# A change to a kernel

A Trainium2 kernel in Tile for eight cores. Each change is traced through the code before it is run; then its result is given, and at the end why.

## The inputs

From the reference program:

~~~python
kernel_name = 'mk_adj_preln_d1_adj_r2_1c4a02'
_drawn_inputs = setup_float32
def setup_float32(seed: int=0):
    np.random.seed(seed)
    _w = jnp.asarray
    def _rec_inputs():
        import jax
        import jax.numpy as jnp
        _gk = jax.random.key(0)
        x = 7.22e-05 + 1 * jax.random.normal(jax.random.fold_in(_gk, 1), (16, 512, 512), jnp.float32)
        _a = jax.random.bernoulli(jax.random.fold_in(_gk, 2), 0.03125, (16, 512, 512))
        _a = jnp.logical_or(_a, jnp.swapaxes(_a, -1, -2))
        _a = jnp.logical_or(_a, jnp.eye(512, dtype=bool))
        _af = _a.astype(jnp.float32)
        _af = _af * jax.random.uniform(jax.random.fold_in(_gk, 3), (16, 512, 512), jnp.float32, 0.05, 4.42607)
        adj = _af
        return (x, adj)
    x, adj = _rec_inputs()
    def _L0_gnn_setup():
        import jax, jax.numpy as jnp
        import numpy as np
        NUM_HEADS = 16
        key = jax.random.key(0)
        ks = jax.random.split(key, 7)
        B, N, D = (16, 256, 512)
        return {'x': jax.random.normal(ks[0], (B, N, D), dtype=jnp.float32), 'spatial_encoding': jax.random.normal(ks[1], (B, N, N), dtype=jnp.float32), 'edge_encoding': jax.random.normal(ks[2], (B, N, N), dtype=jnp.float32), 'Wq': jax.random.normal(ks[3], (D, D), dtype=jnp.float32) * D ** (-0.5), 'Wk': jax.random.normal(ks[4], (D, D), dtype=jnp.float32) * D ** (-0.5), 'Wv': jax.random.normal(ks[5], (D, D), dtype=jnp.float32) * D ** (-0.5), 'Wo': jax.random.normal(ks[6], (D, D), dtype=jnp.float32) * D ** (-0.5)}
    _L0_gnn_all = _L0_gnn_setup()
    _L0_gnn_in = {k: v for k, v in _L0_gnn_all.items() if k in ('Wq', 'Wk', 'Wv', 'Wo')}
    del _L0_gnn_all
    return {'x': x, 'adj': adj, 'L0_gnn_Wq': _L0_gnn_in['Wq'], 'L0_gnn_Wk': _L0_gnn_in['Wk'], 'L0_gnn_Wv': _L0_gnn_in['Wv'], 'L0_gnn_Wo': _L0_gnn_in['Wo']}
def setup_float32(seed=0):
    import zlib
    import numpy as np
    out = dict(_drawn_inputs(seed))
    spreads = {}
    factors = {'L0_gnn_Wq': 3.249, 'L0_gnn_Wk': 3.203}
    for name, (base, spread) in spreads.items():
        noise = np.random.default_rng([zlib.crc32(name.encode()), seed]).standard_normal(out[name].shape)
        drawn = base * np.exp(spread * noise) if base else spread * noise
        out[name] = jnp.asarray(drawn.astype(out[name].dtype))
    for name, factor in factors.items():
        out[name] = (out[name] * factor).astype(out[name].dtype)
    return out
def setup_inputs():
    return {k: jnp.asarray(v).astype(jnp.bfloat16) for k, v in setup_float32(0).items()}
~~~

## The kernel

This version passes the check below.

~~~python
import concourse.bass as bass
import concourse.mybir as mybir
import concourse.tile as tile
from concourse.libnrt import (
    PhysicalAddress,
    get_dma_mask_from_physical,
    logical_to_physical_core_id,
)
BF = mybir.dt.bfloat16
F32 = mybir.dt.float32
AF = mybir.ActivationFunctionType
ALU = mybir.AluOpType
ENG = mybir.EngineType
NB = 2
N = 512
D = 512
T = 4
G = 4
HPG = 4
HD = 32
SCALE = float(D) ** -0.5
EPS = 1e-5
def input_shard_spec():
    ax = ("core_a", "core_b", "hbm")
    return {"x": (ax, None, None), "adj": (ax, None, None)}
def kernel(tc, ins, outs):
    nc = tc.nc
    out = outs[0]
    x, adj = ins["x"], ins["adj"]
    wins = {k: ins["L0_gnn_W" + k] for k in "qkvo"}
    with (
        tc.sbuf_pool(name="const", bufs=1) as cp,
        tc.sbuf_pool(name="work", bufs=2) as wp,
        tc.psum_pool(name="ps", bufs=3) as ps,
    ):
        ident = cp.tile([128, 128], BF, name="ident")
        nc.gpsimd.memset(ident[:], 1.0)
        nc.gpsimd.affine_select(
            out=ident[:], in_=ident[:], compare_op=ALU.is_equal, fill=0.0,
            base=0, pattern=[[-1, 128]], channel_multiplier=1,
        )
        epst = cp.tile([128, 1], F32, name="epst")
        nc.gpsimd.memset(epst[:], EPS)
        chunks = [(0, 0, 4), (1, 0, 2), (1, 2, 2)]
        recv = [cp.tile([128, 7, L * D], BF, name=f"recv{i}") for i, (_, _, L) in enumerate(chunks)]
        xs = [cp.tile([128, T, D], BF, name=f"xs{b}") for b in range(NB)]
        an = [cp.tile([128, T, N], BF, name=f"an{b}") for b in range(NB)]
        wn = {k: cp.tile([128, 4, D], BF, name=f"wn_{k}", tag="wn", bufs=3) for k in "qkvo"}
        wt = {k: cp.tile([128, 4, D], BF, name=f"wt_{k}") for k in "qkvo"}
        def load_x(b, ts, eng):
            eng.dma_start(
                out=xs[b][:, ts, :], in_=x[b].rearrange("(p t) d -> p t d", t=T)[:, ts, :]
            )
        def load_w(k, cs, eng):
            eng.dma_start(
                out=wn[k][:, cs, :], in_=wins[k].rearrange("(c p) d -> p c d", p=128)[:, cs, :]
            )
        def load_adj(b, eng):
            eng.dma_start(out=an[b][:], in_=adj[b].rearrange("(p t) m -> p t m", t=T))
        load_x(0, slice(0, 1), nc.sync)
        load_x(0, slice(1, 2), nc.scalar)
        load_x(0, slice(2, 3), nc.sync)
        load_x(0, slice(3, 4), nc.scalar)
        load_w("q", slice(0, 1), nc.sync)
        load_w("k", slice(0, 1), nc.scalar)
        load_adj(0, nc.sync)
        load_w("q", slice(1, 4), nc.sync)
        load_w("k", slice(1, 4), nc.sync)
        load_w("v", slice(0, 4), nc.sync)
        load_x(1, slice(0, 4), nc.sync)
        load_adj(1, nc.sync)
        load_w("o", slice(0, 4), nc.sync)
        va = [cp.tile([128, T, 16, HD + 1], BF, name=f"va{b}") for b in range(NB)]
        for b in range(NB):
            nc.gpsimd.memset(va[b][:, :, :, HD:HD + 1], 1.0)
        hT = [cp.tile([128, 4, N], BF, name=f"hT{b}", tag="hy", bufs=3) for b in range(NB)]
        ET = [cp.tile([128, T, N], BF, name=f"ET{b}") for b in range(NB)]
        qT = [[cp.tile([128, N], BF, name=f"qT{b}{g}") for g in range(G)] for b in range(NB)]
        kT = [[cp.tile([128, N], BF, name=f"kT{b}{g}") for g in range(G)] for b in range(NB)]
        osb = [cp.tile([128, T, D], BF, name=f"osb{b}") for b in range(NB)]
        oT = [[cp.tile([128, N], BF, name=f"oT{b}{g}") for g in range(G)] for b in range(NB)]
        ysb = [cp.tile([128, T, D], BF, name=f"y{b}", tag="hy", bufs=3) for b in range(NB)]
        def m_tile(dt=F32):
            return ps.tile([128, 2048 // mybir.dt.size(dt)], dt, name="m", tag="m", bufs=2)
        def transpose_n(srcs):
            pt = m_tile(BF)
            for i, s in enumerate(srcs):
                nc.tensor.transpose(pt[:, i * 128:(i + 1) * 128], s, ident[:])
            n = len(srcs)
            return pt[:, :n * 128].rearrange("p (a b) -> p a b", a=n)
        def evac(dst, src, on_act):
            with tc.high_priority():
                if on_act:
                    nc.scalar.copy(dst, src)
                else:
                    nc.vector.tensor_copy(dst, src)
        def w_t(k, eb, on_act=True):
            pt = transpose_n([wn[k][:, eb, dk * 128:(dk + 1) * 128] for dk in range(4)])
            evac(wt[k][:, :, eb * 128:(eb + 1) * 128], pt, on_act)
        xh = [None, None]
        def layernorm(b):
            xh[b] = wp.tile([128, T, D], BF, name="xh", tag="xh", bufs=1)
            st = wp.tile([128, T, 6], F32, name="st")
            mv = wp.tile([128, T, 2], F32, name="mv")
            ln = wp.tile([128, T], F32, name="ln")
            rs = wp.tile([128, T], F32, name="rs")
            for t in range(T):
                nc.vector.bn_stats(st[:, t, :], xs[b][:, t, :])
            for t in range(T):
                nc.vector.bn_aggr(mv[:, t, :], st[:, t, :])
            nc.scalar.activation(ln[:], mv[:, :, 1], AF.Ln, bias=epst[:])
            nc.scalar.activation(rs[:], ln[:], AF.Exp, scale=-0.5)
            for t in range(T):
                nc.vector.tensor_scalar(
                    xh[b][:, t, :], xs[b][:, t, :], mv[:, t, 0:1], rs[:, t:t + 1],
                    ALU.subtract, ALU.mult,
                )
        def h_t(b, t):
            pt = transpose_n([xh[b][:, t, dk * 128:(dk + 1) * 128] for dk in range(4)])
            with tc.high_priority():
                nc.vector.tensor_scalar(hT[b][:, :, t * 128:(t + 1) * 128], pt, 0.0, None, ALU.max)
        def adj_t(b, t):
            cols = an[b][:].rearrange("p t (q u) -> p t u q", u=T)
            pt = transpose_n([cols[:, tt, t, :] for tt in range(T)])
            with tc.high_priority():
                nc.scalar.activation(
                    ET[b][:, t, :].rearrange("p (a c) -> p a c", a=4), pt, AF.Exp, scale=2.0
                )
        def qk(k, b, g):
            dst = (qT if k == "q" else kT)[b][g]
            pm = m_tile()
            for dk in range(4):
                nc.tensor.matmul(
                    pm[:], lhsT=wt[k][:, dk, g * 128:(g + 1) * 128], rhs=hT[b][:, dk, :],
                    start=dk == 0, stop=dk == 3,
                )
            with tc.high_priority():
                if k == "q":
                    nc.vector.tensor_scalar(dst[:], pm[:], SCALE, None, ALU.mult)
                else:
                    nc.vector.tensor_copy(dst[:], pm[:])
        def v_proj(b, t):
            pm = m_tile()
            for dk in range(4):
                nc.tensor.matmul(
                    pm[:], lhsT=hT[b][:, dk, t * 128:(t + 1) * 128], rhs=wt["v"][:, dk, :],
                    start=dk == 0, stop=dk == 3,
                )
            evac(va[b][:, t, :, :HD], pm[:].rearrange("p (h d) -> p h d", d=HD), True)
        Ps = {}
        def visit(b, g, t0, L, u):
            W = 128 * L
            per = 512 // W
            P = wp.tile([128, HPG, per, W], BF, name="P", tag="P", bufs=10)
            Ps[b, g, t0, u] = P
            S = [ps.tile([128, 2, 512], F32, name="S", tag="S", bufs=3) for _ in range(2)]
            with tc.high_priority():
                for i in range(per):
                    mt = u * per + i
                    for h4 in range(HPG):
                        r = slice(h4 * HD, (h4 + 1) * HD)
                        nc.tensor.matmul(
                            S[h4 // 2][:, h4 % 2, i * W:(i + 1) * W],
                            lhsT=kT[b][g][r, mt * 128:(mt + 1) * 128],
                            rhs=qT[b][g][r, t0 * 128:t0 * 128 + W],
                            start=True, stop=True, tile_position=(h4 * HD, 0),
                        )
                for pair in range(2):
                    nc.scalar.activation(
                        P[:, 2 * pair:2 * pair + 2, :, :],
                        S[pair][:].rearrange("p j (i w) -> p j i w", w=W), AF.Exp,
                    )
        def bias(b, g, t0, L, u):
            W = 128 * L
            per = 512 // W
            P = Ps[b, g, t0, u]
            e = ET[b][:, u * per:(u + 1) * per, t0 * 128:t0 * 128 + W]
            nc.vector.tensor_tensor(
                P[:], P[:], e.unsqueeze(1).to_broadcast([128, HPG, per, W]), ALU.mult
            )
        def pv(b, g, t0, L, pair):
            per = 4 // L
            om = m_tile()
            ov = om[:, :L * 2 * (HD + 1)].rearrange("p (l j c) -> p l j c", l=L, j=2)
            for l in range(L):
                for j in range(2):
                    h4 = pair * 2 + j
                    for mt in range(T):
                        nc.tensor.matmul(
                            ov[:, l, j, :],
                            lhsT=Ps[b, g, t0, mt // per][:, h4, mt % per, l * 128:(l + 1) * 128],
                            rhs=va[b][:, mt, g * HPG + h4, :],
                            start=mt == 0, stop=mt == T - 1,
                        )
            rec = wp.tile([128, L, 2, 1], F32, name="rec", tag="rec", bufs=4)
            h0 = (g * HPG + pair * 2) * HD
            with tc.high_priority():
                nc.vector.reciprocal(rec[:], ov[:, :, :, HD:HD + 1])
                nc.vector.tensor_tensor(
                    osb[b][:, t0:t0 + L, h0:h0 + 2 * HD].rearrange("p l (j c) -> p l j c", j=2),
                    ov[:, :, :, :HD], rec[:].to_broadcast([128, L, 2, HD]), ALU.mult,
                )
        def o_t(b, g, t0, L):
            pt = transpose_n([osb[b][:, t0 + l, g * 128:(g + 1) * 128] for l in range(L)])
            with tc.high_priority():
                nc.vector.tensor_copy(
                    oT[b][g][:, t0 * 128:(t0 + L) * 128].rearrange("p (a c) -> p a c", a=L), pt
                )
        def out_proj(b, t):
            pm = m_tile()
            for g in range(G):
                nc.tensor.matmul(
                    pm[:], lhsT=oT[b][g][:, t * 128:(t + 1) * 128], rhs=wt["o"][:, g, :],
                    start=g == 0, stop=g == G - 1,
                )
            with tc.high_priority():
                nc.vector.tensor_tensor(ysb[b][:, t, :], pm[:], xs[b][:, t, :], ALU.add)
        with tc.collective(
            replica_groups=[list(range(8))], shared_outs=[r[:] for r in recv], sems=len(chunks)
        ) as cc:
            def exchange(ci):
                b, t0, L = chunks[ci]
                mine = ysb[b][:, t0:t0 + L, :].rearrange("p t d -> p (t d)")
                for arm in tc.SwitchCoreId([ENG.Pool, ENG.SP], n=128):
                    lead = arm.logical - arm.logical % 8
                    root = logical_to_physical_core_id(lead, arm.node_id_4)
                    if arm.logical == lead:
                        total = 0
                        for r in range(1, 8):
                            other = logical_to_physical_core_id(lead + r, arm.node_id_4)
                            total += bin(get_dma_mask_from_physical(other, root)).count("1")
                        rows = out.rearrange("(r b) (p t) d -> r b p t d", b=NB, t=T)
                        nc.sync.dma_start(
                            out=rows[0, b, :, t0:t0 + L, :], in_=ysb[b][:, t0:t0 + L, :]
                        )
                        if ci == 0:
                            cc.wait_entry_barrier(synchronizes=[])
                        cc.wait_inc(cc.sems[ci], total, acquire=[recv[ci][:]])
                        for r in range(1, 8):
                            nc.sync.dma_start(
                                out=rows[r, b, :, t0:t0 + L, :],
                                in_=recv[ci][:, r - 1, :].rearrange("p (t d) -> p t d", t=L),
                            )
                    else:
                        pa = PhysicalAddress.from_phys(root, node_id=arm.node_id_4)
                        cc.remote_dma(
                            recv[ci][:, arm.logical - lead - 1, :], mine,
                            remote_sem=cc.sems[ci], pid=pa.pnc, routing_id=pa.rid,
                            dma_engine_mask=get_dma_mask_from_physical(int(arm) % 128, root),
                        )
            fill = {
                0: [("at", 0, 0), ("at", 0, 1), ("wt", "q", 1), ("wt", "k", 1)],
                1: [("at", 0, 2), ("at", 0, 3), ("q", 0, 1)],
                2: [("k", 0, 1), ("wt", "v", 0), ("wt", "v", 1)],
                3: [("wt", "v", 2), ("wt", "v", 3), ("v", 0, 0)],
                4: [("v", 0, 1), ("wt", "q", 2), ("wt", "k", 2)],
                5: [("v", 0, 2), ("v", 0, 3)],
                6: [("pv", 0, 0, 0, 4, 0), ("q", 0, 2)],
                7: [("pv", 0, 0, 0, 4, 1), ("k", 0, 2), ("ot", 0, 0, 0, 4)],
                8: [("wt", "q", 3), ("wt", "k", 3), ("ln", 1)],
                9: [("pv", 0, 1, 0, 4, 0), ("q", 0, 3)],
                10: [("pv", 0, 1, 0, 4, 1), ("k", 0, 3), ("ot", 0, 1, 0, 4)],
                11: [("ht", 1, 0), ("ht", 1, 1), ("at", 1, 0), ("at", 1, 1)],
                12: [("ht", 1, 2), ("ht", 1, 3), ("at", 1, 2), ("at", 1, 3)],
                13: [("pv", 0, 2, 0, 4, 0), ("pv", 0, 2, 0, 4, 1)],
                14: [("q", 1, 0), ("wt", "o", 0), ("wt", "o", 1), ("ot", 0, 2, 0, 4)],
                15: [("k", 1, 0), ("wt", "o", 2), ("wt", "o", 3)],
                16: [("q", 1, 1), ("v", 1, 0)],
                17: [("k", 1, 1), ("pv", 0, 3, 0, 4, 0)],
                18: [("q", 1, 2), ("pv", 0, 3, 0, 4, 1)],
                19: [("k", 1, 2), ("ot", 0, 3, 0, 4), ("v", 1, 1)],
                20: [("q", 1, 3), ("v", 1, 2)],
                21: [("k", 1, 3), ("v", 1, 3)],
                22: [("op", 0, 0), ("pv", 1, 0, 0, 2, 0), ("pv", 1, 0, 0, 2, 1)],
                23: [("op", 0, 1), ("op", 0, 2), ("ot", 1, 0, 0, 2)],
                24: [("op", 0, 3), ("ex", 0), ("pv", 1, 1, 0, 2, 0), ("pv", 1, 1, 0, 2, 1)],
                25: [("pv", 1, 2, 0, 2, 0), ("pv", 1, 2, 0, 2, 1), ("ot", 1, 1, 0, 2)],
                26: [("pv", 1, 3, 0, 2, 0), ("pv", 1, 3, 0, 2, 1), ("ot", 1, 2, 0, 2)],
                27: [("ot", 1, 3, 0, 2), ("op", 1, 0)],
                28: [("op", 1, 1), ("ex", 1), ("pv", 1, 0, 2, 2, 0), ("pv", 1, 0, 2, 2, 1)],
                29: [("ot", 1, 0, 2, 2)],
                30: [("pv", 1, 1, 2, 2, 0), ("pv", 1, 1, 2, 2, 1)],
                31: [("ot", 1, 1, 2, 2)],
                32: [("pv", 1, 2, 2, 2, 0), ("pv", 1, 2, 2, 2, 1),
                     ("ot", 1, 2, 2, 2), ("pv", 1, 3, 2, 2, 0), ("pv", 1, 3, 2, 2, 1),
                     ("ot", 1, 3, 2, 2), ("op", 1, 2), ("op", 1, 3), ("ex", 2)],
            }
            ops = {
                "wt": w_t, "at": adj_t, "ht": h_t, "v": v_proj, "pv": pv, "ot": o_t,
                "op": out_proj, "ex": exchange, "ln": layernorm,
                "q": lambda b, g: qk("q", b, g), "k": lambda b, g: qk("k", b, g),
            }
            visits = [(0, g, 0, 4, u) for g in range(G) for u in range(4)]
            visits += [(1, g, t0, 2, u) for t0 in (0, 2) for g in range(G) for u in range(2)]
            with tc.manual_schedule(engines={ENG.PE}):
                warm = m_tile()
                for _ in range(40):
                    nc.tensor.matmul(warm[:, :128], lhsT=ident[:], rhs=ident[:], start=True, stop=True)
                w_t("q", 0)
                w_t("k", 0)
                layernorm(0)
                for t in range(T):
                    h_t(0, t)
                qk("q", 0, 0)
                qk("k", 0, 0)
                for i, v in enumerate(visits):
                    visit(*v)
                    for f in fill[i]:
                        ops[f[0]](*f[1:])
                    bias(*v)
                for f in fill[32]:
                    ops[f[0]](*f[1:])
~~~

## The check

Each version is built for the chip and then run in the instruction-level simulator with its race detector on. The run must end, and the outputs must be finite and agree with the reference within bounds. A version can fail by a data race, a semaphore race, a deadlock, NaN or inf, wrong values, a read of memory that it has not written, or a refusal by the build. The simulator fills memory that was never written with NaN and refuses most reads of bytes that still belong to an earlier tile. Tile gives a tile its slot at its first write; tiles of one tag take their slots in the order in which the code first writes them, while other ready work may be reordered; a deadlock over slots is found when the kernel is built.

## Change 1, to the kernel above

~~~diff
--- before.py
+++ after.py
@@ -39,9 +39,9 @@
             out=ident[:], in_=ident[:], compare_op=ALU.is_equal, fill=0.0,
             base=0, pattern=[[-1, 128]], channel_multiplier=1,
         )
-        epst = cp.tile([128, 1], F32, name="epst")
-        nc.gpsimd.memset(epst[:], EPS)
-        chunks = [(0, 0, 4), (1, 0, 2), (1, 2, 2)]
+        epsn = cp.tile([128, 1], F32, name="epsn")
+        nc.gpsimd.memset(epsn[:], -0.5)
+        chunks = [(0, 0, 4), (1, 0, 2), (1, 2, 1), (1, 3, 1)]
         recv = [cp.tile([128, 7, L * D], BF, name=f"recv{i}") for i, (_, _, L) in enumerate(chunks)]
         xs = [cp.tile([128, T, D], BF, name=f"xs{b}") for b in range(NB)]
         an = [cp.tile([128, T, N], BF, name=f"an{b}") for b in range(NB)]
@@ -94,7 +94,7 @@
                     nc.scalar.copy(dst, src)
                 else:
                     nc.vector.tensor_copy(dst, src)
-        def w_t(k, eb, on_act=True):
+        def w_t(k, eb, on_act=False):
             pt = transpose_n([wn[k][:, eb, dk * 128:(dk + 1) * 128] for dk in range(4)])
             evac(wt[k][:, :, eb * 128:(eb + 1) * 128], pt, on_act)
         xh = [None, None]
@@ -102,14 +102,17 @@
             xh[b] = wp.tile([128, T, D], BF, name="xh", tag="xh", bufs=1)
             st = wp.tile([128, T, 6], F32, name="st")
             mv = wp.tile([128, T, 2], F32, name="mv")
-            ln = wp.tile([128, T], F32, name="ln")
+            ve = wp.tile([128, T], F32, name="ve")
             rs = wp.tile([128, T], F32, name="rs")
             for t in range(T):
                 nc.vector.bn_stats(st[:, t, :], xs[b][:, t, :])
-            for t in range(T):
                 nc.vector.bn_aggr(mv[:, t, :], st[:, t, :])
-            nc.scalar.activation(ln[:], mv[:, :, 1], AF.Ln, bias=epst[:])
-            nc.scalar.activation(rs[:], ln[:], AF.Exp, scale=-0.5)
+                if t % 2 == 1:
+                    h = slice(t - 1, t + 1)
+                    nc.vector.tensor_scalar(ve[:, h], mv[:, h, 1], EPS, None, ALU.add)
+                    nc.gpsimd.tensor_tensor(
+                        rs[:, h], ve[:, h], epsn[:].to_broadcast([128, 2]), ALU.pow
+                    )
             for t in range(T):
                 nc.vector.tensor_scalar(
                     xh[b][:, t, :], xs[b][:, t, :], mv[:, t, 0:1], rs[:, t:t + 1],
@@ -136,9 +139,9 @@
                 )
             with tc.high_priority():
                 if k == "q":
-                    nc.vector.tensor_scalar(dst[:], pm[:], SCALE, None, ALU.mult)
+                    nc.scalar.mul(dst[:], pm[:], SCALE)
                 else:
-                    nc.vector.tensor_copy(dst[:], pm[:])
+                    nc.scalar.copy(dst[:], pm[:])
         def v_proj(b, t):
             pm = m_tile()
             for dk in range(4):
@@ -147,58 +150,67 @@
                     start=dk == 0, stop=dk == 3,
                 )
             evac(va[b][:, t, :, :HD], pm[:].rearrange("p (h d) -> p h d", d=HD), True)
-        Ps = {}
-        def visit(b, g, t0, L, u):
-            W = 128 * L
-            per = 512 // W
-            P = wp.tile([128, HPG, per, W], BF, name="P", tag="P", bufs=10)
-            Ps[b, g, t0, u] = P
-            S = [ps.tile([128, 2, 512], F32, name="S", tag="S", bufs=3) for _ in range(2)]
-            with tc.high_priority():
-                for i in range(per):
-                    mt = u * per + i
-                    for h4 in range(HPG):
+        NV = 32
+        RING = 9
+        ring = cp.tile([128, 4 * RING, 512], BF, name="ring")
+        visits = [(0, g, 0, 4, u) for g in range(G) for u in range(4)]
+        visits += [(1, g, t0, L, u) for t0, L in ((0, 2), (2, 1), (3, 1)) for g in range(G)
+                   for u in range(L)]
+        slot = {}
+        for i, v in enumerate(visits):
+            slot[v] = (i % RING) * 4
+        def triple(k):
+            S = ps.tile([128, 3, 512], F32, name="S", tag="S", bufs=2)
+            units = range(3 * k, min(3 * k + 3, 4 * NV))
+            with tc.high_priority():
+                for i in range(4):
+                    for n, un in enumerate(units):
+                        b, g, t0, L, u = visits[un // 4]
+                        h4, W = un % 4, 128 * L
+                        per = 512 // W
+                        if i >= per:
+                            continue
+                        mt = u * per + i
                         r = slice(h4 * HD, (h4 + 1) * HD)
                         nc.tensor.matmul(
-                            S[h4 // 2][:, h4 % 2, i * W:(i + 1) * W],
+                            S[:, n, i * W:(i + 1) * W],
                             lhsT=kT[b][g][r, mt * 128:(mt + 1) * 128],
                             rhs=qT[b][g][r, t0 * 128:t0 * 128 + W],
                             start=True, stop=True, tile_position=(h4 * HD, 0),
                         )
-                for pair in range(2):
-                    nc.scalar.activation(
-                        P[:, 2 * pair:2 * pair + 2, :, :],
-                        S[pair][:].rearrange("p j (i w) -> p j i w", w=W), AF.Exp,
-                    )
+                s0, n = (3 * k) % (4 * RING), len(units)
+                nc.scalar.activation(ring[:, s0:s0 + n, :], S[:, :n, :], AF.Exp)
         def bias(b, g, t0, L, u):
             W = 128 * L
             per = 512 // W
-            P = Ps[b, g, t0, u]
+            s0 = slot[b, g, t0, L, u]
+            P = ring[:, s0:s0 + 4, :].rearrange("p h (i w) -> p h i w", w=W)
             e = ET[b][:, u * per:(u + 1) * per, t0 * 128:t0 * 128 + W]
             nc.vector.tensor_tensor(
-                P[:], P[:], e.unsqueeze(1).to_broadcast([128, HPG, per, W]), ALU.mult
+                P, P, e.unsqueeze(1).to_broadcast([128, HPG, per, W]), ALU.mult
             )
-        def pv(b, g, t0, L, pair):
+        def pv(b, g, t0, L, h0, nh):
             per = 4 // L
             om = m_tile()
-            ov = om[:, :L * 2 * (HD + 1)].rearrange("p (l j c) -> p l j c", l=L, j=2)
+            ov = om[:, :L * nh * (HD + 1)].rearrange("p (l j c) -> p l j c", l=L, j=nh)
             for l in range(L):
-                for j in range(2):
-                    h4 = pair * 2 + j
+                for j in range(nh):
                     for mt in range(T):
+                        s0 = slot[b, g, t0, L, mt // per] + h0 + j
+                        w0 = (mt % per) * 128 * L + l * 128
                         nc.tensor.matmul(
                             ov[:, l, j, :],
-                            lhsT=Ps[b, g, t0, mt // per][:, h4, mt % per, l * 128:(l + 1) * 128],
-                            rhs=va[b][:, mt, g * HPG + h4, :],
+                            lhsT=ring[:, s0, w0:w0 + 128],
+                            rhs=va[b][:, mt, g * HPG + h0 + j, :],
                             start=mt == 0, stop=mt == T - 1,
                         )
-            rec = wp.tile([128, L, 2, 1], F32, name="rec", tag="rec", bufs=4)
-            h0 = (g * HPG + pair * 2) * HD
+            rec = wp.tile([128, L, nh, 1], F32, name="rec", tag="rec", bufs=4)
+            c0 = (g * HPG + h0) * HD
             with tc.high_priority():
                 nc.vector.reciprocal(rec[:], ov[:, :, :, HD:HD + 1])
                 nc.vector.tensor_tensor(
-                    osb[b][:, t0:t0 + L, h0:h0 + 2 * HD].rearrange("p l (j c) -> p l j c", j=2),
-                    ov[:, :, :, :HD], rec[:].to_broadcast([128, L, 2, HD]), ALU.mult,
+                    osb[b][:, t0:t0 + L, c0:c0 + nh * HD].rearrange("p l (j c) -> p l j c", j=nh),
+                    ov[:, :, :, :HD], rec[:].to_broadcast([128, L, nh, HD]), ALU.mult,
                 )
         def o_t(b, g, t0, L):
             pt = transpose_n([osb[b][:, t0 + l, g * 128:(g + 1) * 128] for l in range(L)])
@@ -255,43 +267,41 @@
                 3: [("wt", "v", 2), ("wt", "v", 3), ("v", 0, 0)],
                 4: [("v", 0, 1), ("wt", "q", 2), ("wt", "k", 2)],
                 5: [("v", 0, 2), ("v", 0, 3)],
-                6: [("pv", 0, 0, 0, 4, 0), ("q", 0, 2)],
-                7: [("pv", 0, 0, 0, 4, 1), ("k", 0, 2), ("ot", 0, 0, 0, 4)],
-                8: [("wt", "q", 3), ("wt", "k", 3), ("ln", 1)],
-                9: [("pv", 0, 1, 0, 4, 0), ("q", 0, 3)],
-                10: [("pv", 0, 1, 0, 4, 1), ("k", 0, 3), ("ot", 0, 1, 0, 4)],
-                11: [("ht", 1, 0), ("ht", 1, 1), ("at", 1, 0), ("at", 1, 1)],
+                6: [("pv", 0, 0, 0, 4, 0, 2), ("q", 0, 2)],
+                7: [("pv", 0, 0, 0, 4, 2, 2), ("k", 0, 2)],
+                8: [("wt", "q", 3), ("wt", "k", 3), ("ln", 1), ("ot", 0, 0, 0, 4)],
+                9: [("pv", 0, 1, 0, 4, 0, 2), ("q", 0, 3)],
+                10: [("pv", 0, 1, 0, 4, 2, 2), ("k", 0, 3)],
+                11: [("ht", 1, 0), ("ht", 1, 1), ("at", 1, 0), ("at", 1, 1), ("ot", 0, 1, 0, 4)],
                 12: [("ht", 1, 2), ("ht", 1, 3), ("at", 1, 2), ("at", 1, 3)],
-                13: [("pv", 0, 2, 0, 4, 0), ("pv", 0, 2, 0, 4, 1)],
-                14: [("q", 1, 0), ("wt", "o", 0), ("wt", "o", 1), ("ot", 0, 2, 0, 4)],
-                15: [("k", 1, 0), ("wt", "o", 2), ("wt", "o", 3)],
-                16: [("q", 1, 1), ("v", 1, 0)],
-                17: [("k", 1, 1), ("pv", 0, 3, 0, 4, 0)],
-                18: [("q", 1, 2), ("pv", 0, 3, 0, 4, 1)],
-                19: [("k", 1, 2), ("ot", 0, 3, 0, 4), ("v", 1, 1)],
-                20: [("q", 1, 3), ("v", 1, 2)],
-                21: [("k", 1, 3), ("v", 1, 3)],
-                22: [("op", 0, 0), ("pv", 1, 0, 0, 2, 0), ("pv", 1, 0, 0, 2, 1)],
-                23: [("op", 0, 1), ("op", 0, 2), ("ot", 1, 0, 0, 2)],
-                24: [("op", 0, 3), ("ex", 0), ("pv", 1, 1, 0, 2, 0), ("pv", 1, 1, 0, 2, 1)],
-                25: [("pv", 1, 2, 0, 2, 0), ("pv", 1, 2, 0, 2, 1), ("ot", 1, 1, 0, 2)],
-                26: [("pv", 1, 3, 0, 2, 0), ("pv", 1, 3, 0, 2, 1), ("ot", 1, 2, 0, 2)],
-                27: [("ot", 1, 3, 0, 2), ("op", 1, 0)],
-                28: [("op", 1, 1), ("ex", 1), ("pv", 1, 0, 2, 2, 0), ("pv", 1, 0, 2, 2, 1)],
-                29: [("ot", 1, 0, 2, 2)],
-                30: [("pv", 1, 1, 2, 2, 0), ("pv", 1, 1, 2, 2, 1)],
-                31: [("ot", 1, 1, 2, 2)],
-                32: [("pv", 1, 2, 2, 2, 0), ("pv", 1, 2, 2, 2, 1),
-                     ("ot", 1, 2, 2, 2), ("pv", 1, 3, 2, 2, 0), ("pv", 1, 3, 2, 2, 1),
-                     ("ot", 1, 3, 2, 2), ("op", 1, 2), ("op", 1, 3), ("ex", 2)],
+                13: [("pv", 0, 2, 0, 4, 0, 2), ("q", 1, 0)],
+                14: [("pv", 0, 2, 0, 4, 2, 2), ("k", 1, 0)],
+                15: [("q", 1, 1), ("wt", "o", 0), ("wt", "o", 1), ("ot", 0, 2, 0, 4)],
+                16: [("k", 1, 1), ("wt", "o", 2), ("wt", "o", 3)],
+                17: [("pv", 0, 3, 0, 4, 0, 2), ("q", 1, 2)],
+                18: [("pv", 0, 3, 0, 4, 2, 2), ("k", 1, 2)],
+                19: [("ot", 0, 3, 0, 4), ("v", 1, 0), ("op", 0, 0)],
+                20: [("q", 1, 3), ("v", 1, 1), ("op", 0, 1)],
+                21: [("k", 1, 3), ("op", 0, 2), ("v", 1, 2)],
+                22: [("op", 0, 3), ("ex", 0), ("v", 1, 3)],
+                23: [("pv", 1, 0, 0, 2, 0, 4)],
+                24: [("pv", 1, 1, 0, 2, 0, 4), ("ot", 1, 0, 0, 2)],
+                25: [("pv", 1, 2, 0, 2, 0, 4), ("ot", 1, 1, 0, 2)],
+                26: [("pv", 1, 3, 0, 2, 0, 4), ("ot", 1, 2, 0, 2)],
+                27: [("pv", 1, 0, 2, 1, 0, 4), ("ot", 1, 3, 0, 2), ("op", 1, 0)],
+                28: [("op", 1, 1), ("ex", 1), ("pv", 1, 1, 2, 1, 0, 4), ("ot", 1, 0, 2, 1)],
+                29: [("pv", 1, 2, 2, 1, 0, 4), ("ot", 1, 1, 2, 1)],
+                30: [("pv", 1, 3, 2, 1, 0, 4), ("ot", 1, 2, 2, 1)],
+                31: [("pv", 1, 0, 3, 1, 0, 4), ("ot", 1, 3, 2, 1), ("op", 1, 2), ("ex", 2)],
+                32: [("pv", 1, 1, 3, 1, 0, 4), ("ot", 1, 0, 3, 1), ("pv", 1, 2, 3, 1, 0, 4),
+                     ("ot", 1, 1, 3, 1), ("pv", 1, 3, 3, 1, 0, 4),
+                     ("ot", 1, 2, 3, 1), ("ot", 1, 3, 3, 1), ("op", 1, 3), ("ex", 3)],
             }
             ops = {
                 "wt": w_t, "at": adj_t, "ht": h_t, "v": v_proj, "pv": pv, "ot": o_t,
                 "op": out_proj, "ex": exchange, "ln": layernorm,
                 "q": lambda b, g: qk("q", b, g), "k": lambda b, g: qk("k", b, g),
             }
-            visits = [(0, g, 0, 4, u) for g in range(G) for u in range(4)]
-            visits += [(1, g, t0, 2, u) for t0 in (0, 2) for g in range(G) for u in range(2)]
             with tc.manual_schedule(engines={ENG.PE}):
                 warm = m_tile()
                 for _ in range(40):
@@ -303,10 +313,17 @@
                     h_t(0, t)
                 qk("q", 0, 0)
                 qk("k", 0, 0)
+                done = 0
                 for i, v in enumerate(visits):
-                    visit(*v)
-                    for f in fill[i]:
-                        ops[f[0]](*f[1:])
+                    need = -(-4 * (i + 1) // 3)
+                    items = list(fill[i])
+                    while done < need:
+                        triple(done)
+                        done += 1
+                        n = (len(items) + 1) // 2 if done < need else len(items)
+                        for f in items[:n]:
+                            ops[f[0]](*f[1:])
+                        items = items[n:]
                     bias(*v)
                 for f in fill[32]:
                     ops[f[0]](*f[1:])
~~~

### Trace

1. The hunks in diff order.
 - Constants: `epst` becomes `epsn` holding -0.5. `chunks` grows to four, so `recv` and the `sems=len(chunks)` count change.
 - `w_t`: the default evacuation moves from ScalarE to VectorE.
 - `layernorm`: Ln/Exp become a VectorE add of EPS and a GpSimd `ALU.pow`. Tile `ln` becomes `ve`.
 - `qk`: both evacuations move from VectorE to ScalarE.
 - `visit` with tag `P` and its S pairs becomes `triple` with S `[128, 3, 512]` bufs=2 and one `ring` tile. `visits` moves up and ends in L=1 visits.
 - `bias` and `pv` index `ring` through `slot`. `pv` takes `h0, nh`.
 - `fill` is rearranged.
 - The main loop emits triples by `need` and spreads the fill between them.

2. Space. S was 3 × 4 KiB and is now 2 × 6 KiB, which is six banks either way. Tag `m` holds two banks, so the total is eight of eight. Each `S[:, n, ...]` row is 512 fp32, exactly one bank, so no matmul crosses a bank. In SBUF, `ring` is 36 × 512 × 2 = 36 KiB where P took 10 × 4 = 40 KiB. The `recv` lengths sum to 4+2+1+1 = 8, as before. The total shrinks.

3. `layernorm`. `epsn` is written by the memset before use. The `pow` reads `ve` and `epsn`, both in SBUF, and writes `rs` in SBUF, so GpSimd touches no PSUM, which the Trainium skill's PSUM page forbids to it. For t=1, h is 0:2 and `mv[:, h, 1]` has been written by both `bn_aggr` calls; for t=3, h is 2:4. All four columns of `rs` are therefore filled before the normalising loop. (var+EPS)^-0.5 is the earlier exp(-0.5·ln). Whether GpSimd supports pow here the Trainium skill does not say.

4. `qk` and `w_t`. ScalarE reads fp32 PSUM and writes bf16 SBUF; VectorE reads bf16 PSUM and writes bf16 SBUF. Neither writes PSUM, so the four-byte write rule does not apply.

5. Counts. Visits number 16 + 8 + 4 + 4 = 32, matching `NV`, so there are 128 units. `need` for i=31 is ceil(128/3) = 43. Triple 42 covers units 126 and 127, so n=2. Since 36 is a multiple of 3, `s0 + n` never passes 36. Unit un lands at un % 36 = 4·(i % 9) + h4, which agrees with `slot`.

6. Can the loop drop fill items? They are issued only inside `while done < need`. `need` runs 2, 3, 4, 6, 7, 8, 10, 11, 12, 14 and so on, rising by 1 or 2 each trip. When one triple is left, `n = len(items)`, so every item is issued.

7. Ring reuse: is a slot overwritten before its `pv`? Visit v+9 takes the slot of visit v.
 - `pv` of group 0, b=0 (visits 0 to 3) is in fills 6 and 7. Unit 36 comes with triple 12, first issued at i=9.
 - Group 3, b=0 (visits 12 to 15) is in fills 17 and 18. Unit 84 comes with triple 28, at i=21.
 - Visits 16 and 17 are read in fill 23. Unit 100 comes with triple 33, at i=24.
 - Visits 22 and 23 are read in fill 26. Unit 124 comes with triple 41, at i=30.
 Each read is earlier in the program. The `bias` of the last visit used also precedes each `pv`; for example visit 28 gets `bias` at i=28 and `pv` in fill 31.

8. Triples look ahead. A triple closing visit i can hold the first units of visit i+1, so `qT` and `kT` of the next group may be needed one trip earlier than before. Each group's first unit:
 - Visit 4 (group 1): unit 16 is in triple 5, issued at i=3. `("q", 0, 1)` is in fill 1 and `("k", 0, 1)` in fill 2. Written in time.
 - Visit 8 (group 2): unit 32 is in triple 10, `range(30, 33)`. After i=6, `need` = ceil(28/3) = 10, so `done` is 10. At i=7, `need` = ceil(32/3) = 11, so the trip issues `triple(10)` first and all of fill 7 afterwards.

9. Following i=7. Fill 6 holds `("q", 0, 2)`, so `qT[0][2]` is written. Fill 7 is `[("pv", 0, 0, 0, 4, 2, 2), ("k", 0, 2)]`, so `kT[0][2]` is written only after `triple(10)`. Unit 32 is `visits[8]` = (0, 2, 0, 4, 0) with h4 = 0, W = 512, per = 1, mt = 0. Its matmul has `lhsT=kT[b][g][r, mt * 128:(mt + 1) * 128]`, which is `kT[0][2][0:32, 0:128]`. Is there any earlier writer? `kT` tiles are written only in `qk`, through `nc.scalar.copy(dst[:], pm[:])`, and the only call for (0, 2) is the one in fill 7. Could reordering rescue it? `tc.manual_schedule(engines={ENG.PE})` surrounds the code, and the matmul precedes the writer in program order; dependency tracking would make the later copy wait for this read, not the other way round. The stationary operand is therefore read before it exists. The old code issued visit 8 at i=8, after fill 7, so the early read is new.

10. The remaining groups.
 - Visit 12: triple 16 at i=12, `k` in fill 10.
 - Visit 16: triple 21 at i=15, `k` in fill 14.
 - Visit 18: triple 24 at i=18, `k` in fill 16.
 - Visit 20: triple 26 at i=19, `k` in fill 18.
 - Visit 22: triple 29 at i=21. `need` goes 28 to 30, so `triple(28)` is followed by (3+1)//2 = 2 items, the first being `("k", 1, 3)`, then `triple(29)`. In time.
 Only group 2 of batch 0 is short.

11. The PE tiles. Units of one triple sit in separate banks (n picks the bank), and matmuls with different `tile_position` rows go to different n within one triple. So row tiles do not share a bank, which the Trainium skill's PSUM page requires of writes in flight together.

12. `pv` with nh = 4: L=2 gives 2·4·33 = 264 fp32 and L=1 gives 132, within one 512-column bank. Groups there run one after another on disjoint columns, each finished before the next starts, so clearing bits harms no open sum.

13. The exchange. `ex` 2 follows `("op", 1, 2)` in fill 31, and `ex` 3 follows `("op", 1, 3)` in fill 32. `ot` for t0=2 covers groups 0 to 3 in fills 28 to 31, before `op` 1,2; t0=3 is complete in fill 32 before `op` 1,3. Each chunk has its own `recv` and semaphore, and `total` is formed per chunk as before.

14. Weighing. Ring, banks, layernorm and exchange close on the printed lines. The read in step 9 is certain on every schedule: a quarter of one group's keys is consumed before any write. It should be met as a read of unwritten memory. Less likely, it shows as NaN on the way, or as a build stop or deadlock because the tile has no slot before its first write.

Verdict before the run: it reads memory that it has not written, or goes out of bounds (chance of passing: 4 in 100).

### Result

The version read memory that it had not written, or went out of bounds.

~~~text
concourse.bass_interp.WorkerFailure: Worker process crashed during simulation: 1 (exit code 1), 2 (exit code 1), 3 (exit code 1), 4 (exit code 1), 5 (exit code 1), 6 (exit code 1), 7 (exit code 1), 8 (exit code 1)
Worker 1 raised RuntimeError: Attempt to read data for sbuf tensor kT02_155 (id: 40) accessed memory that's uninitialized
(The other workers' errors are in this exception's `raised`, and on stderr.)
~~~

## Trying a fix

Step 9 found this fault: the message's `kT02_155` is likely tile `kT[0][2]` with a suffix added, the stationary operand of unit 32 in `triple(10)`. A repair must write that tile before i=7, so `("k", 0, 2)` belongs in fill 6, beside `("q", 0, 2)`.

~~~diff
--- before.py
+++ after.py
@@ -268,6 +268,6 @@
                 4: [("v", 0, 1), ("wt", "q", 2), ("wt", "k", 2)],
                 5: [("v", 0, 2), ("v", 0, 3)],
-                6: [("pv", 0, 0, 0, 4, 0, 2), ("q", 0, 2)],
-                7: [("pv", 0, 0, 0, 4, 2, 2), ("k", 0, 2)],
+                6: [("pv", 0, 0, 0, 4, 0, 2), ("q", 0, 2), ("k", 0, 2)],
+                7: [("pv", 0, 0, 0, 4, 2, 2)],
                 8: [("wt", "q", 3), ("wt", "k", 3), ("ln", 1), ("ot", 0, 0, 0, 4)],
                 9: [("pv", 0, 1, 0, 4, 0, 2), ("q", 0, 3)],
~~~

At i=6 the loop now issues `triple(8)`, two items, `triple(9)`, then `("k", 0, 2)`, all before `triple(10)`. Its inputs exist: `("wt", "k", 2)` is in fill 4 and `hT[0]` is complete before the loop. Tile sizes and counts stay the same, and both `pv` calls keep their places before the ring reuse at i=9. The remaining risk is a fault hidden behind the first, in the `pow` or the fourth exchange. Chance of passing: 88 in 100.

The patched version passed the check.

The pass confirms that the fourth chunk and the `pow` hid no second fault in the build or the simulator; the patched version was not run on a chip. The patch cures the fault: the projection itself comes before its first reader, so the matmul of unit 32 now depends on the copy that writes `kT[0][2]`. It gives up nothing of the change, only moving one projection from fill 7 to fill 6. By the counts of step 10 no other entry needs mending.

## Why change 1 failed

The rule comes from the code and the simulator's check on unwritten memory: the bytes of a tile that a matmul in this kernel reads must be written earlier in program order. In the earlier kernel, visit 8 was issued at i=8, after all of `fill[7]`, which protected the same `("k", 0, 2)` placement. A chip would be harmed too: by program order a quarter of one head's scores use leftover SBUF bytes as keys (not run).

The trace in hindsight. The forecast was right, by the right cause; steps 8 and 9 decided it. Step 14 is false in "a quarter of one group's keys is consumed before any write": unit 32 reads `[0:32, 0:128]` of a 128 by 512 tile, one sixteenth of the group's keys, or a quarter of one head's. The result settles step 14's alternatives: the build went through and the simulator stopped on an uninitialized read. Step 3's doubt about `ALU.pow` on GpSimd is closed only for the build and simulator: the patched version keeps that line.

To carry over. When a loop is regrouped so that one issue covers the end of one visit and the start of the next, recompute the first trip that reads each group's `qT` and `kT`, and the place within that trip, and compare them with the fill entry that writes these tiles.
